# A change to a kernel

A Trainium2 kernel in raw Bass. Each change is traced through the code before it is run; then its result is given, and at the end why.

## The inputs

From the reference program:

~~~python
kernel_name = 'mk_vit_tower_d1_tok_img768_r4_ecd18a'
~~~

The reference program's inputs, by name, type and shape:

~~~text
x: float32 [2, 32, 128, 128]
L0_tok_conv_w: float32 [128, 32, 8, 8]
L0_tok_conv_b: float32 [128]
L0_tok_ln1_g: float32 [2, 128]
L0_tok_ln1_b: float32 [2, 128]
L0_tok_qkv_w: float32 [2, 128, 1536]
L0_tok_out_w: float32 [2, 512, 128]
L0_tok_out_b: float32 [2, 128]
L0_tok_ln2_g: float32 [2, 128]
L0_tok_ln2_b: float32 [2, 128]
L0_tok_ff1_w: float32 [2, 128, 512]
L0_tok_ff1_b: float32 [2, 512]
L0_tok_ff2_w: float32 [2, 512, 128]
L0_tok_ff2_b: float32 [2, 128]
L0_tok_lnf_g: float32 [128]
L0_tok_lnf_b: float32 [128]
L0_tok_head_w: float32 [128, 192]
L0_tok_head_b: float32 [192]
L0_attn_W_qkv: float32 [192, 576]
L0_attn_W_out: float32 [192, 192]
L0_attn_b_out: float32 [192]
L0_ffn_w_fc: float32 [768, 192]
L0_ffn_b_fc: float32 [768]
L0_ffn_w_proj: float32 [192, 768]
L0_ffn_b_proj: float32 [192]
L0_ffn_alpha_e: float32 [3]
L0_ffn_alpha_r: float32 [3]
~~~

## The kernel

This version passes the check below. Parts that the changes do not touch are left out, as marked.

~~~python
from contextlib import ExitStack
import numpy as np
import concourse.bass as bass
from concourse import mybir
F32 = mybir.dt.float32
F32R = mybir.dt.float32r
ALU = mybir.AluOpType
ACT = mybir.ActivationFunctionType
AX_X = mybir.AxisListType.X
P = 128
IMAGES, LAYERS = 2, 2
CHANNELS, SIDE, PATCH = 32, 128, 8
TOKENS = (SIDE // PATCH) ** 2
TILES = TOKENS // P
D = 128
KCONV = CHANNELS * PATCH * PATCH // P
HEADS, DH = 8, 64
INNER = HEADS * DH
PAIRS = INNER // P
FF = 512
FC = FF // P
# ... lines 22 to 27 stand in the diff
EMBED, RATIO = (96, 144, 192), (2, 3, 4)
MIX = len(EMBED) * len(RATIO)
SEG = 48
HSEG, ESEG = HMAX // SEG, E // SEG
EPS_LN, EPS_Z = 1e-5, 1e-6
STEPS = IMAGES * LAYERS
COL = {}
for _name, _n in (("conv_b", 1), ("ln1_g", LAYERS), ("ln1_b", LAYERS), ("ln2_g", LAYERS), ("ln2_b", LAYERS),
                  ("ff1_b", LAYERS * FC), ("lnf_g", 1), ("lnf_b", 1), ("b_fc", HC)):
    COL[_name] = (sum(n for _, n in COL.values()), _n)
NCOL = sum(n for _, n in COL.values())
# ... lines 39 to 43 left out
CONV_AT = (0, 1, 4, 8, 12, KCONV)
CONV_PIECES = len(CONV_AT) - 1
def build(nc, small, embed0, patches1, qkv_w, rest_w, rows, mix, fc_w, proj_w, head_w, aqkv_w, aout_w, out):
    with ExitStack() as ctx:
        def sb(name, shape, dt=F32):
            return ctx.enter_context(nc.sbuf_tensor(name, shape, dt))
        def sem(name):
            return ctx.enter_context(nc.semaphore(name))
        def sems(name):
            return [sem(f"{name}{i}") for i in range(IMAGES)]
        def per_image(name, shape):
# ... lines 55 to 83 stand in the diff
        headw = sb("headw", [P, E])
        aoutw = sb("aoutw", [EC, ECH, E])
# ... lines 86 to 94 stand in the diff
        fcb = sb("fcb", [P, HC])
        projb = sb("projb", [P, E])
# ... lines 97 to 100 left out
        def ff2w(l, c):
            at = PAIRS * D + FF + c * D
# ... lines 103 to 109 left out
        mv = per_image("mv", [P, TILES, 2])
        var = per_image("var", [P, TILES])
        rstd = per_image("rstd", [P, TILES])
# ... lines 113 to 119 stand in the diff
        rksum = per_image("rksum", [P, PAIRS])
        ktok = shared("ktok", [P, TILES, INNER])
        vtok = shared("vtok", [P, TILES, INNER])
# ... lines 123 to 126 left out
        qn = shared("qn", [P, TILES, INNER])
        qT = shared("qT", [P, TILES, INNER])
        ctxbd = shared("ctxbd", [P, PAIRS, P])
        cw = shared("cw", [P, PAIRS, D])
        hid = shared("hid", [P, FC, TOKENS])
# ... lines 132 to 146 stand in the diff
        SB_, CB = bank[6], bank[7]
        FF2, FF2_LAST = KB, VB
        HB = [KB[0], SB_]
        T3, T4 = [KB[1], KB[0]], [SB_, CB]
        FB = [[SB_, CB, KB[0]], [KB[0], KB[1], SB_]]
        loaded = {n: sem(f"loaded_{n}") for n in (
# ... lines 153 to 155 left out
        consts_set = sem("consts_set")
        alpha_ready = sem("alpha_ready")
        mix_psum = sem("mix_psum")
# ... lines 159 to 165 left out
        stats_done, mv_done, var_ready, rstd_ready, xn_ready, turned, yT_ready, yT_hi_ready, yT_lo_ready = (
            sems(n) for n in ("stats_done", "mv_done", "var_ready", "rstd_ready", "xn_ready", "turned", "yT_ready",
                              "yT_hi_ready", "yT_lo_ready"))
# ... lines 169 to 171 left out
        yT3_hi0_ready = sem("yT3_hi0_ready")
# ... lines 173 to 180 left out
        h_ready, hb_ready, h2_ready, outs_ready = (
            sems(n) for n in ("h_ready", "hb_ready", "h2_ready", "outs_ready"))
# ... lines 183 to 195 stand in the diff
            return 2 * l + 1
        LNF, LN3, LN4 = 2 * LAYERS, 2 * LAYERS + 1, 2 * LAYERS + 2
        block = ctx.enter_context(nc.Block())
        @block.sync
        def _(sp):
            half = KCONV // 2
            for j in range(CONV_PIECES):
                at = slice(CONV_AT[j], CONV_AT[j + 1])
# ... lines 204 to 229 left out
        def _(pe):
# ... lines 231 to 241 left out
            def weight_left(dst, left, right, low_ready, chunks=1, stages=("high", "low")):
                return split_product([(0, 0), (1, 0), (0, 1)], dst, left, right, low_ready, chunks, stages)
            def weight_right(dst, left, right, low_ready, chunks=1, stages=("high", "low")):
                return split_product([(0, 0), (0, 1), (1, 0)], dst, left, right, low_ready, chunks, stages)
# ... lines 246 to 261 left out
            def turn_norm(i, n, dst):
                pe.wait_ge(xn_ready[i], n + 1)
                for t in range(TILES):
# ... lines 265 to 272 stand in the diff
                pe.wait_ge(yT_hi_ready[i], LN1(l) + 1)
                for b in range(2):
                    for c in range(2):
                        at = INNER + (2 * b + c) * P
# ... lines 277 to 355 left out
                mm.then_inc(ff2_done[i], 1)
            def mix_fc_masks():
# ... lines 358 to 366 stand in the diff
                    mm = nc.tensor.matmul(KB[1][:, at:at + ESEG + 1], mask_h[:, c * P:(c + 1) * P], alpha_eseg[:],
                                          start=True, stop=True)
                mm.then_inc(mix_psum, 1)
            def head(i):
                pe.wait_ge(loaded["head"], 16)
                pe.wait_ge(yT_ready[i], LNF + 1)
                for t in range(TILES):
# ... lines 374 to 389 stand in the diff
                    pe.wait_ge(x_new[1], LAYERS)
                if i == 0:
                    pe.wait_ge(x_mid[1], LAYERS)
# ... lines 393 to 454 stand in the diff
                if i and first == 0:
                    pe.wait_ge(outs_ready[0], TILES)
                for c in range(first, last):
                    pe.wait_ge(hid3_ready, HC * i + c + 1)
# ... lines 459 to 503 left out
            turn_norm(1, LN2(1), QB[0])
            ff1(1, 1)
            turn_norm(0, LN3, T3)
# ... lines 507 to 531 stand in the diff
            for g in range(3):
                fc3(1, g)
            proj3(1, 0, HC)
        @block.vector
        def _(dve):
            def norm_stats(i, n, src, width, ready, count):
                dve.wait_ge(ready, count)
                for t in range(TILES):
                    nc.vector.bn_stats(stats[i][:, t, :], src[:, t, 0:width]).then_inc(stats_done[i], 1)
                for t in range(TILES):
                    dve.wait_ge(stats_done[i], TILES * n + t + 1)
                    nc.vector.bn_aggr(mv[i][:, t, :], stats[i][:, t, :]).then_inc(mv_done[i], 1)
                dve.wait_ge(mv_done[i], TILES * (n + 1))
                nc.vector.tensor_scalar(var[i][:], mv[i][:, :, 1], EPS_LN, None, ALU.add).then_inc(var_ready[i], 1)
            def norm_apply(i, n, src, width):
                dve.wait_ge(rstd_ready[i], n + 1)
                for t in range(TILES):
                    last = nc.vector.tensor_scalar(xn[i][:, t, 0:width], src[:, t, 0:width], mv[i][:, t, 0:1],
                                                   rstd[i][:, t:t + 1], ALU.subtract, ALU.mult)
                last.then_inc(xn_ready[i], 1)
            def norm_out_hi(i, n, bankof, g, b):
                dve.wait_ge(turned[i], n + 1)
                nc.vector.tensor_scalar(yT_hi[i][:], bankof[:, 0:TOKENS], g, b, ALU.mult,
                                        ALU.add).then_inc(yT_hi_ready[i], 1)
            def norm_out_lo(i, n):
                dve.wait_ge(yT_ready[i], n + 1)
                dve.wait_ge(yT_hi_ready[i], n + 1)
                nc.vector.tensor_tensor(yT_lo[i][:], yT[i][:], yT_hi[i][:].bitcast(F32),
# ... lines 560 to 572 stand in the diff
            def x_from_embedding(i, bankof):
                dve.wait_ge(emb_turned[i], 1)
# ... lines 575 to 621 left out
            def add_ff(l, i, banks):
                dve.wait_ge(ff2_done[i], l + 1)
                dve.wait_ge(xb_ready[i], 2 * l + 2)
                for t in range(TILES):
                    last = nc.vector.tensor_tensor(x[i][:, t, :], banks[t][:, 0:D], xb[i][:, t, :], ALU.add)
                last.then_inc(x_new[i], 1)
            def bias_row(name):
                return rows_sb[:, ROW[name]:ROW[name] + E].unsqueeze(1).to_broadcast([P, TILES, E])
            def h_from_head(i):
                dve.wait_ge(head_done, i + 1)
                dve.wait_ge(loaded["rows"], 16)
# ... lines 633 to 675 stand in the diff
                nc.vector.tensor_tensor(h[i][:].rearrange("p t e -> p (t e)"), VB[1][:, 0:TILES * E],
                                        hb[i][:].rearrange("p t e -> p (t e)"), ALU.add).then_inc(h2_ready[i], 1)
            def add_ff3(i):
                dve.wait_ge(hb_ready[i], 2)
                for t in range(TILES):
                    dve.wait_ge(proj_done, TILES * i + t + 1)
                    nc.vector.tensor_tensor(outs[i][:, t, :], QB[t][:, 0:E], hb[i][:, t, :],
                                            ALU.add).then_inc(outs_ready[i], 1)
# ... lines 684 to 689 stand in the diff
            nc.vector.tensor_scalar(alpha_mask_e[:], mask_e, alpha_e, alpha_r, ALU.mult, ALU.mult).then_inc(alpha_ready, 1)
            nc.vector.tensor_scalar(alpha_eseg[:, 0:ESEG], mask_eseg, alpha_e, alpha_r, ALU.mult, ALU.mult)
            nc.vector.tensor_scalar(alpha_eseg[:, ESEG:], ones[0:MIX, 0:1], alpha_e, alpha_r,
                                    ALU.mult, ALU.mult).then_inc(alpha_ready, 1)
            x_from_embedding(0, KB[1])
            norm_stats(0, LN1(0), x[0], D, x_ready[0], 1)
            def qkv0_low_part(n):
                at = slice((1, 0, 2)[n] * INNER, ((1, 0, 2)[n] + 1) * INNER)
# ... lines 698 to 745 left out
            norm_apply(0, LN3, h[0], E)
            norm_out3(0, LN3, T3)
            add_ff(1, 1, FF2_LAST)
# ... lines 749 to 780 stand in the diff
            norm_out3(1, LN4, T4)
            add_ff3(0)
            add_ff3(1)
        @block.scalar
        def _(act):
            def embedding_bias(i, bankof):
                act.wait_ge(conv_done, i + 1)
                nc.scalar.activation(embT[i][:], bankof[:, 0:TOKENS], ACT.Identity,
# ... lines 789 to 795 stand in the diff
                act.wait_ge(mix_psum, 2)
                nc.scalar.activation(proj_mix[:].rearrange("p c s -> p (c s)"), KB[1][:, 0:HC * (ESEG + 1)],
                                     ACT.Copy).then_inc(mix_copied, 1)
            def norm_out(i, n, bankof, g, b):
                act.wait_ge(turned[i], n + 1)
                if n != LNF:
                    act.wait_ge(yT_hi_ready[i], n + 1)
                nc.scalar.activation(yT[i][:], bankof[:, 0:TOKENS], ACT.Identity, bias=b,
# ... lines 804 to 815 stand in the diff
                for c in range(PAIRS):
# ... lines 817 to 820 left out
            def q_exp(l, i, t):
                act.wait_ge(qsub_ready[i], TILES * l + t + 1)
                nc.scalar.activation(q[i][:, t, :], q[i][:, t, :], ACT.Exp).then_inc(qexp_ready[i], 1)
# ... lines 824 to 835 left out
            def q_to_sbuf(l, i, t):
                act.wait_ge(q_turned[i], TILES * l + t + 1)
                nc.scalar.activation(qT[i][:, t, :], QB[t][:], ACT.Copy).then_inc(qT_odd_ready[i], 1)
            def gelu(l, i):
                for c in range(FC):
                    act.wait_ge(ff1_done[i], 2 * l + c // 2 + 1)
                    src = (SB_ if c < 2 else CB)
# ... lines 843 to 858 stand in the diff
                    act.wait_ge(fc_done, HC // 2 * i + hc // 2 + 1)
                    src = FB[i][hc // 2]
                    nc.scalar.activation(hid3[i][:, hc, :], src[:, (hc % 2) * TOKENS:(hc % 2 + 1) * TOKENS],
                                         ACT.Gelu_apprx_tanh, bias=fcb[:, hc:hc + 1]).then_inc(hid3_ready, 1)
            copy_fc_masks()
            act.wait_ge(loaded["small"], 16)
# ... lines 865 to 872 left out
            for s in range(STEPS):
# ... lines 874 to 902 left out
                if s == 0:
                    act.wait_ge(loaded["qkv1"], 16)
                    for third in (1, 0, 2):
                        at = slice(third * INNER, (third + 1) * INNER)
                        weight_high_part("qkv1", qkvw[1][:, at], qkvw_parts[1][0][:, at])
            copy_proj_masks()
            norm_out(1, LN2(1), QB[0], col("ln2_g", 1), col("ln2_b", 1))
            gelu(1, 1)
# ... lines 911 to 927 stand in the diff
        def _(pool):
# ... lines 929 to 931 left out
            def norm_out_lo(i, n):
                pool.wait_ge(yT_ready[i], n + 1)
                pool.wait_ge(yT_hi_ready[i], n + 1)
# ... lines 935 to 942 left out
            def normalise_q(l, i, t):
                pool.wait_ge(rqsum_ready[i], TILES * l + t + 1)
                nc.gpsimd.tensor_tensor(qn[i][:, t, :].rearrange("p (h d) -> p h d", h=HEADS),
                                        q[i][:, t, :].rearrange("p (h d) -> p h d", h=HEADS),
                                        rqsum[i][:, t, :].unsqueeze(2).to_broadcast([P, HEADS, DH]),
                                        ALU.mult).then_inc(qn_ready[i], 1)
            def add_bias3(i, which, row, ready):
                pool.wait_ge(ready, 1)
                nc.gpsimd.tensor_tensor(hb[i][:], h[i][:], row.unsqueeze(1).to_broadcast([P, TILES, E]),
                                        ALU.add).then_inc(hb_ready[i], 1)
# ... lines 953 to 966 stand in the diff
                for c in range(HC):
                    view = projw[:, c, :].rearrange("p (s n) -> p s n", n=SEG)
                    last = nc.gpsimd.tensor_tensor(view, view,
                                                   proj_mix[:, c, 0:ESEG].unsqueeze(2).to_broadcast([P, ESEG, SEG]),
                                                   ALU.mult)
                last.then_inc(mixed_weights, 1)
            def weight_low_part(name, n, raw, hi, lo):
                pool.wait_ge(split_hi[name], n)
                nc.gpsimd.tensor_tensor(lo, raw, hi.bitcast(F32), ALU.subtract).then_inc(split_lo[name], 1)
# ... lines 976 to 983 left out
            for s in range(STEPS):
# ... lines 985 to 1002 left out
                    add_bias(i, "out_b", l, x_new[i], l)
# ... lines 1004 to 1010 stand in the diff
                if s == 1:
# ... lines 1012 to 1016 left out
                if s == 0:
                    weight_low_part("ff1_0", 1, ff1w_all(0), ff1w_parts[0][0][:], ff1w_parts[0][1][:])
# ... lines 1019 to 1025 stand in the diff
            mix_proj()
            rsqrt(1, LN3)
            rsqrt(0, LN4)
            add_bias3(0, "b_proj", projb[:], h2_ready[0])
            add_bias3(1, "b_out", rows_sb[:, ROW["b_out"]:ROW["b_out"] + E], h_ready[1])
            rsqrt(1, LN4)
# ... lines 1032 to 1037 stand in the diff
    a = {k: np.asarray(v) for k, v in inputs.items()}
    T = "L0_tok_"
# ... lines 1040 to 1044 left out
    patches1 = _chunks(xt[1], P)
    cols = [a[T + "conv_b"][None]]
# ... lines 1047 to 1054 stand in the diff
    rest = [np.concatenate([_chunks(a[T + "out_w"][l], P).reshape(P, -1), a[T + "ff1_w"][l],
                            _chunks(a[T + "ff2_w"][l], P).reshape(P, -1)], axis=1) for l in range(LAYERS)]
    mask_h = np.array([[u < r * e for u in range(HMAX)] for e in EMBED for r in RATIO], np.float32)
    mask_e = np.array([[u < e for u in range(E)] for e in EMBED for r in RATIO], np.float32)
    alpha_e = np.repeat(a["L0_ffn_alpha_e"], len(RATIO))[:, None]
    alpha_r = np.tile(a["L0_ffn_alpha_r"], len(EMBED))[:, None]
# ... lines 1061 to 1069 stand in the diff
    nc = bacc.Bacc("TRN2", target_bir_lowering=False, num_devices=1)
    args = {k: nc.dram_tensor(f"in_{k}", v.shape, F32, kind="ExternalInput").ap() for k, v in host.items()}
# ... lines 1072 to 1076 left out
~~~

## The check

Each version is built for the chip and then run in the instruction-level simulator with its race detector on. The run must end, and the outputs must be finite and agree with the reference within bounds. A version can fail by a data race, a semaphore race, a deadlock, NaN or inf, wrong values, a read of memory that it has not written, or a refusal by the build. The simulator fills memory that was never written with NaN and refuses most reads of bytes that still belong to an earlier tile.

## Change 1, to the kernel above

~~~diff
--- before.py
+++ after.py
@@ -22,6 +22,9 @@
 E = 192
 EC = 96
 ECH = E // EC
+EA, EB = 128, 64
+HG = 6
+KVW = EC + HG
 H3, D3 = 12, 16
 HMAX = 768
 HC = HMAX // P
@@ -55,29 +58,29 @@
             return [sb(f"{name}{i}", shape) for i in range(IMAGES)]
         def shared(name, shape):
             return [sb(name, shape)] * IMAGES
-        small_sb = sb("small_sb", [P, P + EC + NCOL])
+        small_sb = sb("small_sb", [P, P + KVW + NCOL])
         ident = small_sb[:, 0:P]
-        headmask = small_sb[0:EC, P:P + EC]
+        headmask = small_sb[0:EC, P:P + KVW]
         def col(name, n=0, parts=P):
-            at = P + EC + COL[name][0] + n
+            at = P + KVW + COL[name][0] + n
             return small_sb[0:parts, at:at + 1]
         embed_sb = sb("embed_sb", [P, KCONV, D + TOKENS])
         patches1_sb = sb("patches1_sb", [P, KCONV, TOKENS])
         spare = embed_sb[:].rearrange("p c n -> p (c n)")
         qkvw = [sb("qkvw0", [P, 3 * INNER]), spare[:, 0:3 * INNER]]
-        aqkvw = spare[0:EC, 3 * INNER:3 * INNER + ECH * 3 * E].rearrange("p (c n) -> p c n", c=ECH)
+        aqkvw = spare[:, 3 * INNER:3 * INNER + ECH * 3 * E].rearrange("p (c n) -> p c n", c=ECH)
         fc_at = 3 * INNER + ECH * 3 * E
-        fcw_raw = spare[0:EC, fc_at:fc_at + ECH * HMAX].rearrange("p (c n) -> p c n", c=ECH)
+        fcw_raw = spare[:, fc_at:fc_at + ECH * HMAX].rearrange("p (c n) -> p c n", c=ECH)
         def parts(name, shape):
             return sb(f"{name}_hi", shape, F32R), sb(f"{name}_lo", shape, F32R)
         qkvw_parts = [parts(f"qkvw{l}", [P, 3 * INNER]) for l in range(LAYERS)]
         ff1w_parts = [parts(f"ff1w{l}", [P, FF]) for l in range(LAYERS)]
-        aqkvw_parts = parts("aqkvw", [EC, ECH, 3 * E])
-        fcw_parts = parts("fcw", [EC, ECH, HMAX])
+        aqkvw_parts = parts("aqkvw", [P, ECH, 3 * E])
+        fcw_parts = parts("fcw", [P, ECH, HMAX])
         restw = [sb(f"restw{l}", [P, PAIRS * D + FF + FC * D]) for l in range(LAYERS)]
         rows_sb = sb("rows_sb", [P, NROW])
-        mix_sb = sb("mix_sb", [MIX, HMAX + E + HSEG + ESEG + 2])
-        mix_at = np.cumsum([0, HMAX, E, HSEG, ESEG, 1, 1])
+        mix_sb = sb("mix_sb", [MIX, HMAX + E + EB + HSEG + ESEG + 2])
+        mix_at = np.cumsum([0, HMAX, E + EB, HSEG, ESEG, 1, 1])
         mask_h, mask_e, mask_hseg, mask_eseg, alpha_e, alpha_r = (
             mix_sb[:, int(a):int(b)] for a, b in zip(mix_at[:-1], mix_at[1:]))
         projw_raw = sb("projw_raw", [P, HC, E])
@@ -86,9 +89,9 @@
         ones = sb("ones", [P, E])
         minus_half = sb("minus_half", [P, TILES])
         alpha = sb("alpha", [MIX, P])
-        alpha_mask_e = sb("alpha_mask_e", [MIX, E])
+        alpha_mask_e = sb("alpha_mask_e", [MIX, E + EB])
         alpha_eseg = sb("alpha_eseg", [MIX, ESEG + 1])
-        fc_mix = sb("fc_mix", [EC, ECH, HSEG])
+        fc_mix = sb("fc_mix", [P, ECH, HSEG])
         proj_mix = sb("proj_mix", [P, HC, ESEG + 1])
         fcw = fcw_raw
         projw = projw_raw
@@ -113,7 +116,8 @@
         xn = per_image("xn", [P, TILES, E])
         yT = per_image("yT", [P, TOKENS])
         yT_hi, yT_lo = (list(z) for z in zip(*(parts(f"yT{i}", [P, TOKENS]) for i in range(IMAGES))))
-        yT3_hi, yT3_lo = (list(z) for z in zip(*(parts(f"yT3_{i}", [EC, ECH, TOKENS]) for i in range(IMAGES))))
+        yT3_hi, yT3_lo = (list(z) for z in zip(*(parts(f"yT3_{i}", [P, TOKENS]) for i in range(IMAGES))))
+        yT3_rest = [sb(f"yT3_rest{i}", [P, TOKENS], F32R) for i in range(IMAGES)]
         nkmax = per_image("nkmax", [P, PAIRS])
         kexp = shared("kexp", [P, PAIRS, TOKENS])
         ksum = per_image("ksum", [P, PAIRS])
@@ -132,15 +136,14 @@
         qk3m = [b[:, :, 0:2 * E] for b in q]
         qk3e = [b[:].rearrange("p c t -> p (c t)").rearrange("p (t n) -> p t n", t=TILES)[:, :, 0:2 * E] for b in kexp]
         qk3 = [b[:, :, 0:2 * E] for b in ktok]
-        v3 = [b[:, :, 0:E] for b in vtok]
-        qks3 = [b[:, :, 0:E] for b in qT]
-        qz3 = [b[:, :, 0:E] for b in qn]
+        v3 = per_image("v3", [P, TILES, ECH, KVW])
+        att3 = [b[:, :, 0:E] for b in qn]
         hid3 = [patches1_sb[:, HC * i:HC * (i + 1), :] for i in range(IMAGES)]
-        kv3 = per_image("kv3", [EC, ECH, EC])
+        kv3 = per_image("kv3", [EC, ECH, KVW])
         den3 = per_image("den3", [P, TILES, H3])
         z3 = per_image("z3", [P, TILES, H3])
-        qzT3 = per_image("qzT3", [EC, ECH, TOKENS])
-        cw3 = per_image("cw3", [EC, ECH, E])
+        qT3 = per_image("qT3", [EC, ECH, TOKENS])
+        attT3 = per_image("attT3", [EC, ECH, TOKENS])
         outs = per_image("outs", [P, TILES, E])
         bank = [ctx.enter_context(nc.psum_tensor(f"bank{i}", [P, 512], F32)) for i in range(8)]
         KB, QB, VB = bank[0:2], bank[2:4], bank[4:6]
@@ -183,13 +186,12 @@
         stored = sem("stored")
         head_done, qk3_done, v3_done, qk3m_ready, qk3e_ready, qk3_ready, v3_ready = (
             sem(n) for n in ("head_done", "qk3_done", "v3_done", "qk3m_ready", "qk3e_ready", "qk3_ready", "v3_ready"))
-        kv3_done, kv3_ready, qks3_ready, den3_sum, den3_ready, z3_ready, qz3_ready = (
-            sem(n) for n in ("kv3_done", "kv3_ready", "qks3_ready", "den3_sum", "den3_ready",
-                             "z3_ready", "qz3_ready"))
-        ksum3_done = sem("ksum3_done")
-        cw3_done, cw3_ready, qz3_turned, qzT3_ready, out3_done, fc_done, hid3_ready, proj_done = (
-            sem(n) for n in ("cw3_done", "cw3_ready", "qz3_turned", "qzT3_ready", "out3_done", "fc_done",
-                             "hid3_ready", "proj_done"))
+        kv3_done, kv3_ready, q3_turned, qT3_ready, num3_done, den3_ready, z3_ready, att3_ready = (
+            sem(n) for n in ("kv3_done", "kv3_ready", "q3_turned", "qT3_ready", "num3_done", "den3_ready",
+                             "z3_ready", "att3_ready"))
+        att3_turned, attT3_ready, out3_done, fc_done, hid3_ready, proj_done = (
+            sem(n) for n in ("att3_turned", "attT3_ready", "out3_done", "fc_done", "hid3_ready", "proj_done"))
+        lo_rest_cleared = sem("lo_rest_cleared")
         def LN1(l):
             return 2 * l
         def LN2(l):
@@ -265,8 +267,8 @@
                     if n <= LNF:
                         mm = nc.tensor.transpose(dst[:, t * P:(t + 1) * P], xn[i][:, t, 0:D], ident)
                     else:
-                        for c in range(ECH):
-                            mm = nc.tensor.transpose(dst[c][0:EC, t * P:(t + 1) * P], xn[i][:, t, c * EC:(c + 1) * EC], ident)
+                        mm = nc.tensor.transpose(dst[0][:, t * P:(t + 1) * P], xn[i][:, t, 0:EA], ident)
+                        mm = nc.tensor.transpose(dst[1][0:EB, t * P:(t + 1) * P], xn[i][:, t, EA:E], ident)
                 mm.then_inc(turned[i], 1)
             def qkv_k(l, i):
                 pe.wait_ge(split_lo[f"qkv{l}"], 1)
@@ -358,9 +360,9 @@
                 pe.wait_ge(loaded["mix"], 16)
                 pe.wait_ge(alpha_ready, 3)
                 for c in range(ECH):
-                    nc.tensor.matmul(SB_[0:EC, c * HSEG:(c + 1) * HSEG], alpha_mask_e[:, c * EC:(c + 1) * EC],
+                    nc.tensor.matmul(SB_[:, c * HSEG:(c + 1) * HSEG], alpha_mask_e[:, c * P:(c + 1) * P],
                                      mask_hseg, start=True, stop=True)
-                nc.tensor.matmul(SB_[:, 128:128 + E], alpha[:], mask_e, start=True, stop=True).then_inc(mix_psum, 1)
+                nc.tensor.matmul(SB_[:, 128:128 + E], alpha[:], mask_e[:, 0:E], start=True, stop=True).then_inc(mix_psum, 1)
             def mix_proj_masks():
                 for c in range(HC):
                     at = c * (ESEG + 1)
@@ -374,16 +376,26 @@
                     mm = nc.tensor.matmul(HB[i][:, t * E:(t + 1) * E], yT[i][:, t * P:(t + 1) * P], headw[:],
                                           start=True, stop=True)
                 mm.then_inc(head_done, 1)
+            def rows192_right(dst, i, t, n, at, stages, low_ready):
+                left_hi = yT3_hi[i][:, t * P:(t + 1) * P]
+                left_lo = yT3_lo[i][:, t * P:(t + 1) * P]
+                left_rest = yT3_rest[i][:, t * P:(t + 1) * P]
+                if "high" in stages:
+                    nc.tensor.matmul(dst, left_hi, aqkvw_parts[0][:, 0, at], start=True, stop=False)
+                    nc.tensor.matmul(dst, left_hi, aqkvw_parts[1][:, 0, at], start=False, stop=False)
+                if "low" in stages:
+                    pe.wait_ge(*low_ready)
+                    nc.tensor.matmul(dst, left_lo, aqkvw_parts[0][:, 0, at], start=False, stop=False)
+                    nc.tensor.matmul(dst, left_rest, aqkvw_parts[0][:, 1, at], start=False, stop=False)
+                    return nc.tensor.matmul(dst, left_rest, aqkvw_parts[1][:, 1, at], start=False, stop=True)
             def qkv3(i):
                 pe.wait_ge(split_lo["aqkv"], ECH)
-                pe.wait_ge(yT_hi_ready[i], LN3)
+                pe.wait_ge(lo_rest_cleared, 2)
                 pe.wait_ge(yT3_hi0_ready, i + 1)
                 for stage in ("high", "low"):
                     for t in range(TILES):
-                        mm = weight_right(QB[t][:, 0:2 * E],
-                                          lambda part, c: (yT3_hi, yT3_lo)[part][i][:, c, t * P:(t + 1) * P],
-                                          lambda part, c: aqkvw_parts[part][:, c, 0:2 * E],
-                                          (yT_lo_ready[i], LN3), ECH, stages=(stage,))
+                        mm = rows192_right(QB[t][:, 0:2 * E], i, t, LN3, slice(0, 2 * E), (stage,),
+                                           (yT_lo_ready[i], LN3))
                         if stage == "low":
                             mm.then_inc(qk3_done, 1)
                 if i == 0:
@@ -393,62 +405,68 @@
                 else:
                     pe.wait_ge(h2_ready[0], 1)
                 for t in range(TILES):
-                    weight_right(VB[t][:, 0:E],
-                                 lambda part, c: (yT3_hi, yT3_lo)[part][i][:, c, t * P:(t + 1) * P],
-                                 lambda part, c: aqkvw_parts[part][:, c, 2 * E:3 * E],
-                                 (yT_lo_ready[i], LN3), ECH).then_inc(v3_done, 1)
-            def k3_over_tokens(i):
+                    rows192_right(VB[t][:, 0:E], i, t, LN3, slice(2 * E, 3 * E), ("high", "low"),
+                                  (yT_lo_ready[i], LN3)).then_inc(v3_done, 1)
+            def context3(i):
                 pe.wait_ge(qk3_ready, TILES * i + TILES)
-                for t in range(TILES):
-                    nc.tensor.matmul(KB[1][:, 0:E], ones[:, 0:P], qk3[i][:, t, E:2 * E],
-                                     start=(t == 0), stop=False)
-                nc.tensor.matmul(KB[1][:, 0:E], ones[0:1, 0:P], ones[0:1, 0:E],
-                                 start=False, stop=True).then_inc(ksum3_done, 1)
-            def context3(i):
                 pe.wait_ge(v3_ready, TILES * i + TILES)
+                pe.wait_ge(consts_set, 5)
                 for c in range(ECH):
                     for t in range(TILES):
-                        mm = nc.tensor.matmul(KB[0][0:EC, c * EC:(c + 1) * EC], v3[i][:, t, c * EC:(c + 1) * EC],
-                                              qk3[i][:, t, E + c * EC:E + (c + 1) * EC],
+                        mm = nc.tensor.matmul(KB[0][0:EC, c * KVW:(c + 1) * KVW],
+                                              qk3[i][:, t, E + c * EC:E + (c + 1) * EC], v3[i][:, t, c, :],
                                               start=(t == 0), stop=(t == TILES - 1))
                 mm.then_inc(kv3_done, 1)
-            def context_out3(i):
-                pe.wait_ge(loaded["aout"], 16)
-                pe.wait_ge(kv3_ready, i + 1)
-                for c in range(ECH):
-                    mm = nc.tensor.matmul(VB[0][0:EC, c * E:(c + 1) * E], kv3[i][:, c, :], aoutw[:, c, :],
-                                          start=True, stop=True)
-                mm.then_inc(cw3_done, 1)
             def turn_q3(i):
-                pe.wait_ge(qz3_ready, i + 1)
+                pe.wait_ge(qk3_ready, TILES * i + TILES)
                 for t in range(TILES):
                     for c in range(ECH):
                         at = c * TOKENS + t * P
-                        mm = nc.tensor.transpose(QB[0][0:EC, at:at + P], qz3[i][:, t, c * EC:(c + 1) * EC], ident)
-                mm.then_inc(qz3_turned, 1)
+                        mm = nc.tensor.transpose(QB[0][0:EC, at:at + P], qk3[i][:, t, c * EC:(c + 1) * EC], ident)
+                mm.then_inc(q3_turned, 1)
+            def numerators3(i):
+                pe.wait_ge(kv3_ready, 2 * (i + 1))
+                pe.wait_ge(qT3_ready, i + 1)
+                for t in range(TILES):
+                    for c in range(ECH):
+                        at = (t * ECH + c) * KVW
+                        mm = nc.tensor.matmul(KB[1][:, at:at + KVW], qT3[i][:, c, t * P:(t + 1) * P], kv3[i][:, c, :],
+                                              start=True, stop=True)
+                mm.then_inc(num3_done, 1)
+            def turn_att3(i):
+                pe.wait_ge(att3_ready, i + 1)
+                for t in range(TILES):
+                    for c in range(ECH):
+                        at = c * TOKENS + t * P
+                        mm = nc.tensor.transpose(VB[0][0:EC, at:at + P], att3[i][:, t, c * EC:(c + 1) * EC], ident)
+                mm.then_inc(att3_turned, 1)
             def attend3(i, t):
                 if t == 0:
-                    pe.wait_ge(cw3_ready, i + 1)
-                    pe.wait_ge(qzT3_ready, i + 1)
+                    pe.wait_ge(loaded["aout"], 16)
+                    pe.wait_ge(attT3_ready, i + 1)
                 for c in range(ECH):
-                    mm = nc.tensor.matmul(VB[1][:, t * E:(t + 1) * E], qzT3[i][:, c, t * P:(t + 1) * P],
-                                          cw3[i][:, c, :], start=(c == 0), stop=(c == ECH - 1))
+                    mm = nc.tensor.matmul(VB[1][:, t * E:(t + 1) * E], attT3[i][:, c, t * P:(t + 1) * P],
+                                          aoutw[:, c, :], start=(c == 0), stop=(c == ECH - 1))
                 if t == TILES - 1:
                     mm.then_inc(out3_done, 1)
             def fc3(i, g):
                 if g == 0:
                     pe.wait_ge(split_lo["fc"], ECH)
-                    pe.wait_ge(yT_hi_ready[i], LN4)
                     pe.wait_ge(yT3_hi0_ready, IMAGES + i + 1)
                 if g == 0 and i == 0:
                     pe.wait_ge(yT_lo_ready[i], LN4)
                 dst = FB[i][g]
                 for j in range(2):
                     hc = 2 * g + j
-                    mm = weight_left(dst[:, j * TOKENS:(j + 1) * TOKENS],
-                                     lambda part, c: fcw_parts[part][:, c, hc * P:(hc + 1) * P],
-                                     lambda part, c: (yT3_hi, yT3_lo)[part][i][:, c, :],
-                                     (yT_lo_ready[i], LN4), ECH)
+                    at = slice(hc * P, (hc + 1) * P)
+                    out_ = dst[:, j * TOKENS:(j + 1) * TOKENS]
+                    nc.tensor.matmul(out_, fcw_parts[0][:, 0, at], yT3_hi[i][:], start=True, stop=False)
+                    nc.tensor.matmul(out_, fcw_parts[1][:, 0, at], yT3_hi[i][:], start=False, stop=False)
+                    if g == 0 and j == 0:
+                        pe.wait_ge(yT_lo_ready[i], LN4)
+                    nc.tensor.matmul(out_, fcw_parts[0][:, 0, at], yT3_lo[i][:], start=False, stop=False)
+                    nc.tensor.matmul(out_, fcw_parts[0][:, 1, at], yT3_rest[i][:], start=False, stop=False)
+                    mm = nc.tensor.matmul(out_, fcw_parts[1][:, 1, at], yT3_rest[i][:], start=False, stop=True)
                 mm.then_inc(fc_done, 1)
             def proj3(i, first, last):
                 pe.wait_ge(mixed_weights, 2)
@@ -507,25 +525,25 @@
             ff2(1, 1, FF2_LAST)
             qkv3(0)
             turn_norm(1, LNF, CB)
-            k3_over_tokens(0)
+            turn_q3(0)
+            context3(0)
             head(1)
-            context3(0)
-            turn_q3(0)
-            context_out3(0)
-            attend3(0, 0)
+            numerators3(0)
             turn_norm(1, LN3, T3)
-            attend3(0, 1)
+            turn_att3(0)
+            for t in range(TILES):
+                attend3(0, t)
             qkv3(1)
             turn_norm(0, LN4, T4)
-            k3_over_tokens(1)
+            turn_q3(1)
             context3(1)
             fc3(0, 0)
-            context_out3(1)
-            turn_q3(1)
+            numerators3(1)
             fc3(0, 1)
+            turn_att3(1)
+            fc3(0, 2)
             for t in range(TILES):
                 attend3(1, t)
-            fc3(0, 2)
             proj3(0, 0, 4)
             turn_norm(1, LN4, T4)
             proj3(0, 4, HC)
@@ -560,13 +578,13 @@
                                         ALU.subtract).then_inc(yT_lo_ready[i], 1)
             def norm_out3(i, n, banks):
                 dve.wait_ge(turned[i], n + 1)
-                nc.vector.tensor_copy(yT3_hi[i][:, 0, :], banks[0][0:EC, 0:TOKENS]).then_inc(yT3_hi0_ready, 1)
+                nc.vector.tensor_copy(yT3_hi[i][:], banks[0][:, 0:TOKENS]).then_inc(yT3_hi0_ready, 1)
                 dve.wait_ge(yT3_hi0_ready, IMAGES * (n - LN3) + i + 1)
-                nc.vector.tensor_tensor(yT3_lo[i][:, 0, :], banks[0][0:EC, 0:TOKENS], yT3_hi[i][:, 0, :].bitcast(F32),
+                nc.vector.tensor_tensor(yT3_lo[i][:], banks[0][:, 0:TOKENS], yT3_hi[i][:].bitcast(F32),
                                         ALU.subtract)
                 dve.wait_ge(yT_hi_ready[i], n)
-                nc.vector.tensor_tensor(yT3_lo[i][:, 1, :], banks[1][0:EC, 0:TOKENS], yT3_hi[i][:, 1, :].bitcast(F32),
-                                        ALU.subtract).then_inc(yT_lo_ready[i], 1)
+                nc.vector.tensor_tensor(yT3_rest[i][EB:P, :], banks[1][0:EB, 0:TOKENS],
+                                        yT3_rest[i][0:EB, :].bitcast(F32), ALU.subtract).then_inc(yT_lo_ready[i], 1)
             def weight_low_part(name, n, raw, hi, lo):
                 dve.wait_ge(split_hi[name], n)
                 nc.vector.tensor_tensor(lo, raw, hi.bitcast(F32), ALU.subtract).then_inc(split_lo[name], 1)
@@ -633,43 +651,43 @@
                 nc.vector.tensor_tensor(h[i][:], HB[i][:, 0:TILES * E].rearrange("p (t e) -> p t e", t=TILES),
                                         bias_row("head_b"), ALU.add).then_inc(h_ready[i], 1)
             def phi3_min(i, t):
-                dve.wait_ge(qk3_done, TILES * i + t + 1)
-                nc.vector.tensor_scalar(qk3m[i][:, t, :], QB[t][:, 0:2 * E], 0.0, None,
+                dve.wait_ge(qk3e_ready, TILES * i + t + 1)
+                nc.vector.tensor_scalar(qk3m[i][:, t, :], qk3e[i][:, t, :], 1.0, None,
                                         ALU.min).then_inc(qk3m_ready, 1)
-            def phi3_sum(i, t):
-                dve.wait_ge(qk3e_ready, TILES * i + t + 1)
-                nc.vector.scalar_tensor_tensor(out=qk3[i][:, t, :], in0=QB[t][:, 0:2 * E], scalar=0.0,
-                                               in1=qk3e[i][:, t, :], op0=ALU.max, op1=ALU.add).then_inc(qk3_ready, 1)
-            def q3_times_k_sum(i):
-                dve.wait_ge(ksum3_done, i + 1)
-                nc.vector.tensor_tensor(qks3[i], qk3[i][:, :, 0:E],
-                                        KB[1][:, 0:E].unsqueeze(1).to_broadcast([P, TILES, E]),
-                                        ALU.mult).then_inc(qks3_ready, 1)
-            def k3_denominator(i):
-                dve.wait_ge(qks3_ready, i + 1)
-                nc.vector.tensor_reduce(den3[i][:],
-                                        qks3[i].rearrange("p t (h d) -> p t h d", d=D3),
-                                        AX_X, ALU.add).then_inc(den3_sum, 1)
+            def phi3_max(i, t):
+                dve.wait_ge(qk3m_ready, TILES * i + t + 1)
+                nc.vector.scalar_tensor_tensor(out=qk3[i][:, t, :], in0=QB[t][:, 0:2 * E], scalar=1.0,
+                                               in1=qk3m[i][:, t, :], op0=ALU.add, op1=ALU.max).then_inc(qk3_ready, 1)
+            def kv3_masked(i):
+                dve.wait_ge(kv3_done, i + 1)
+                kv = KB[0][0:EC, 0:ECH * KVW].rearrange("p (c e) -> p c e", c=ECH)
+                nc.vector.tensor_tensor(kv3[i][:, :, 0:EC], kv[:, :, 0:EC],
+                                        headmask[:, 0:EC].unsqueeze(1).to_broadcast([EC, ECH, EC]),
+                                        ALU.mult).then_inc(kv3_ready, 1)
+                nc.vector.scalar_tensor_tensor(out=kv3[i][:, :, EC:KVW], in0=kv[:, :, EC:KVW], scalar=1.0,
+                                               in1=headmask[:, EC:KVW].unsqueeze(1).to_broadcast([EC, ECH, HG]),
+                                               op0=ALU.add, op1=ALU.mult).then_inc(kv3_ready, 1)
+            def num3(i):
+                return KB[1][:, 0:TILES * ECH * KVW].rearrange("p (n e) -> p n e", e=KVW)
             def z3_from_denominator(i):
-                dve.wait_ge(den3_sum, i + 1)
-                nc.vector.tensor_scalar(den3[i][:], den3[i][:], EPS_Z, None, ALU.add).then_inc(den3_ready, 1)
+                dve.wait_ge(num3_done, i + 1)
+                nc.vector.tensor_scalar(den3[i][:].rearrange("p t (c h) -> p (t c) h", c=ECH), num3(i)[:, :, EC:KVW],
+                                        EPS_Z, None, ALU.add).then_inc(den3_ready, 1)
                 dve.wait_ge(den3_ready, i + 1)
                 nc.vector.reciprocal(z3[i][:], den3[i][:]).then_inc(z3_ready, 1)
             def z3_apply(i):
                 dve.wait_ge(z3_ready, i + 1)
-                nc.vector.tensor_tensor(qz3[i].rearrange("p t (h d) -> p t h d", d=D3), qk3_q(i),
-                                        z3[i][:].unsqueeze(3).to_broadcast([P, TILES, H3, D3]), ALU.mult).then_inc(qz3_ready, 1)
-            def qk3_q(i):
-                return qk3[i][:, :, 0:E].rearrange("p t (h d) -> p t h d", d=D3)
-            def kv3_masked(i):
-                dve.wait_ge(kv3_done, i + 1)
-                nc.vector.tensor_tensor(kv3[i][:], KB[0][0:EC, 0:ECH * EC].rearrange("p (c e) -> p c e", c=ECH),
-                                        headmask.unsqueeze(1).to_broadcast([EC, ECH, EC]),
-                                        ALU.mult).then_inc(kv3_ready, 1)
+                for t in range(TILES):
+                    last = nc.vector.tensor_tensor(
+                        att3[i][:, t, :].rearrange("p (c h d) -> p c h d", c=ECH, d=D3),
+                        num3(i)[:, ECH * t:ECH * (t + 1), 0:EC].rearrange("p c (h d) -> p c h d", d=D3),
+                        z3[i][:, t, :].rearrange("p (c h) -> p c h", c=ECH).unsqueeze(3).to_broadcast([P, ECH, HG, D3]),
+                        ALU.mult)
+                last.then_inc(att3_ready, 1)
             def q3_to_sbuf(i):
-                dve.wait_ge(qz3_turned, i + 1)
-                nc.vector.tensor_copy(qzT3[i][:].rearrange("p c t -> p (c t)"),
-                                      QB[0][0:EC, 0:ECH * TOKENS]).then_inc(qzT3_ready, 1)
+                dve.wait_ge(q3_turned, i + 1)
+                nc.vector.tensor_copy(qT3[i][:].rearrange("p c t -> p (c t)"),
+                                      QB[0][0:EC, 0:ECH * TOKENS]).then_inc(qT3_ready, 1)
             def add_attention3(i):
                 dve.wait_ge(out3_done, i + 1)
                 dve.wait_ge(hb_ready[i], 1)
@@ -684,6 +702,10 @@
             nc.vector.memset(ones[:], 1.0).then_inc(consts_set, 1)
             nc.vector.memset(minus_half[:], -0.5).then_inc(consts_set, 1)
             nc.vector.memset(ctxbd[0][:], 0.0).then_inc(consts_set, 1)
+            for i in range(IMAGES):
+                nc.vector.memset(v3[i][:, :, :, EC:KVW], 1.0).then_inc(consts_set, 1)
+            nc.vector.memset(aqkvw_parts[1][EB:P, 1, :].bitcast(F32), 0.0).then_inc(lo_rest_cleared, 1)
+            nc.vector.memset(fcw_parts[1][EB:P, 1, :].bitcast(F32), 0.0).then_inc(lo_rest_cleared, 1)
             dve.wait_ge(loaded["mix"], 16)
             dve.wait_ge(consts_set, 1)
             nc.vector.tensor_scalar(alpha[:], ones[0:MIX, 0:P], alpha_e, alpha_r, ALU.mult, ALU.mult).then_inc(alpha_ready, 1)
@@ -749,32 +771,25 @@
             norm_stats(1, LNF, x[1], D, x_new[1], LAYERS)
             for t in range(TILES):
                 phi3_min(0, t)
+                phi3_max(0, t)
             norm_apply(1, LNF, x[1], D)
-            for t in range(TILES):
-                phi3_sum(0, t)
-            q3_times_k_sum(0)
-            k3_denominator(0)
+            kv3_masked(0)
             h_from_head(1)
+            norm_stats(1, LN3, h[1], E, h_ready[1], 1)
             z3_from_denominator(0)
             z3_apply(0)
-            kv3_masked(0)
-            norm_stats(1, LN3, h[1], E, h_ready[1], 1)
             norm_apply(1, LN3, h[1], E)
             norm_out3(1, LN3, T3)
             add_attention3(0)
             norm_stats(0, LN4, h[0], E, h2_ready[0], 1)
             for t in range(TILES):
                 phi3_min(1, t)
+                phi3_max(1, t)
             norm_apply(0, LN4, h[0], E)
-            for t in range(TILES):
-                phi3_sum(1, t)
             norm_out3(0, LN4, T4)
-            q3_times_k_sum(1)
-            k3_denominator(1)
             kv3_masked(1)
             z3_from_denominator(1)
             z3_apply(1)
-            q3_to_sbuf(1)
             add_attention3(1)
             norm_stats(1, LN4, h[1], E, h2_ready[1], 1)
             norm_apply(1, LN4, h[1], E)
@@ -789,7 +804,7 @@
                                      bias=col("conv_b")).then_inc(embT_ready[i], 1)
             def copy_fc_masks():
                 act.wait_ge(mix_psum, 1)
-                nc.scalar.activation(fc_mix[:].rearrange("p c s -> p (c s)"), SB_[0:EC, 0:ECH * HSEG],
+                nc.scalar.activation(fc_mix[:].rearrange("p c s -> p (c s)"), SB_[:, 0:ECH * HSEG],
                                      ACT.Copy).then_inc(mix_copied, 1)
                 nc.scalar.activation(projb[:], SB_[:, 128:128 + E], ACT.Copy).then_inc(mix_copied, 1)
             def copy_proj_masks():
@@ -804,12 +819,12 @@
                                      scale=g).then_inc(yT_ready[i], 1)
             def norm_out3_hi1(i, n, banks):
                 act.wait_ge(turned[i], n + 1)
-                nc.scalar.activation(yT3_hi[i][:, 1, :], banks[1][0:EC, 0:TOKENS],
+                nc.scalar.activation(yT3_rest[i][0:EB, :], banks[1][0:EB, 0:TOKENS],
                                      ACT.Copy).then_inc(yT_hi_ready[i], 1)
             def q3_to_sbuf(i):
-                act.wait_ge(qz3_turned, i + 1)
-                nc.scalar.activation(qzT3[i][:].rearrange("p c t -> p (c t)"),
-                                     QB[0][0:EC, 0:ECH * TOKENS], ACT.Copy).then_inc(qzT3_ready, 1)
+                act.wait_ge(q3_turned, i + 1)
+                nc.scalar.activation(qT3[i][:].rearrange("p c t -> p (c t)"),
+                                     QB[0][0:EC, 0:ECH * TOKENS], ACT.Copy).then_inc(qT3_ready, 1)
             def weight_high_part(name, raw, hi):
                 nc.scalar.activation(hi, raw, ACT.Copy).then_inc(split_hi[name], 1)
             def k_exp(l, i):
@@ -843,16 +858,17 @@
                     nc.scalar.activation(hid[i][:, c, :], src[:, (c % 2) * TOKENS:(c % 2 + 1) * TOKENS], ACT.Gelu,
                                          bias=col("ff1_b", l * FC + c)).then_inc(hid_ready[i], 1)
             def phi3_exp(i, t):
-                act.wait_ge(qk3m_ready, TILES * i + t + 1)
-                nc.scalar.activation(qk3e[i][:, t, :], qk3m[i][:, t, :], ACT.Exp).then_inc(qk3e_ready, 1)
+                act.wait_ge(qk3_done, TILES * i + t + 1)
+                nc.scalar.activation(qk3e[i][:, t, :], QB[t][:, 0:2 * E], ACT.Exp).then_inc(qk3e_ready, 1)
             def v3_to_sbuf(i):
                 for t in range(TILES):
                     act.wait_ge(v3_done, TILES * i + t + 1)
-                    nc.scalar.activation(v3[i][:, t, :], VB[t][:, 0:E], ACT.Copy).then_inc(v3_ready, 1)
-            def context3_to_sbuf(i):
-                act.wait_ge(cw3_done, i + 1)
-                nc.scalar.activation(cw3[i][:].rearrange("p c e -> p (c e)"), VB[0][0:EC, 0:ECH * E],
-                                     ACT.Copy).then_inc(cw3_ready, 1)
+                    nc.scalar.activation(v3[i][:, t, :, 0:EC], VB[t][:, 0:E].rearrange("p (c e) -> p c e", c=ECH),
+                                         ACT.Copy).then_inc(v3_ready, 1)
+            def att3_to_sbuf(i):
+                act.wait_ge(att3_turned, i + 1)
+                nc.scalar.activation(attT3[i][:].rearrange("p c t -> p (c t)"), VB[0][0:EC, 0:ECH * TOKENS],
+                                     ACT.Copy).then_inc(attT3_ready, 1)
             def gelu3(i, first, last):
                 act.wait_ge(mixed_weights, 1)
                 for hc in range(first, last):
@@ -911,17 +927,19 @@
             norm_out3_hi1(0, LN3, T3)
             for t in range(TILES):
                 phi3_exp(0, t)
+            v3_to_sbuf(0)
             norm_out(1, LNF, CB, col("lnf_g"), col("lnf_b"))
-            v3_to_sbuf(0)
             q3_to_sbuf(0)
-            context3_to_sbuf(0)
             norm_out3_hi1(1, LN3, T3)
+            att3_to_sbuf(0)
             for t in range(TILES):
                 phi3_exp(1, t)
             v3_to_sbuf(1)
             norm_out3_hi1(0, LN4, T4)
-            context3_to_sbuf(1)
-            gelu3(0, 0, HC)
+            q3_to_sbuf(1)
+            gelu3(0, 0, 4)
+            att3_to_sbuf(1)
+            gelu3(0, 4, HC)
             norm_out3_hi1(1, LN4, T4)
             gelu3(1, 0, HC)
         @block.gpsimd
@@ -953,14 +971,14 @@
             def mix_biases():
                 pool.wait_ge(mix_copied, 3)
                 pool.wait_ge(loaded["rows"], 16)
-                b_fc = small_sb[:, P + EC + COL["b_fc"][0]:P + EC + COL["b_fc"][0] + HC]
+                b_fc = small_sb[:, P + KVW + COL["b_fc"][0]:P + KVW + COL["b_fc"][0] + HC]
                 nc.gpsimd.tensor_tensor(fcb[:], proj_mix[:, :, ESEG], b_fc, ALU.mult)
                 nc.gpsimd.tensor_tensor(projb[:], projb[:], rows_sb[:, ROW["b_proj"]:ROW["b_proj"] + E],
                                         ALU.mult).then_inc(mixed_weights, 1)
             def mix_fc(c):
                 pool.wait_ge(loaded["fc"], 16)
                 view = fcw[:, c, :].rearrange("p (s n) -> p s n", n=SEG)
-                nc.gpsimd.tensor_tensor(view, view, fc_mix[:, c, :].unsqueeze(2).to_broadcast([EC, HSEG, SEG]),
+                nc.gpsimd.tensor_tensor(view, view, fc_mix[:, c, :].unsqueeze(2).to_broadcast([P, HSEG, SEG]),
                                         ALU.mult).then_inc(fc_mixed, 1)
             def mix_proj():
                 pool.wait_ge(loaded["proj"], 16)
@@ -1004,7 +1022,7 @@
                 if s == 1:
                     qkv1_low_part(1)
                 if s == 3:
-                    weight_low_part("aqkv", 1, aqkvw[:, 1, :], aqkvw_parts[0][:, 1, :], aqkvw_parts[1][:, 1, :])
+                    weight_low_part("aqkv", 1, aqkvw[0:EB, 1, :], aqkvw_parts[0][0:EB, 1, :], aqkvw_parts[1][0:EB, 1, :])
                 if s == 2:
                     mix_fc(0)
                 rsqrt(1 - i, LN1((s + 1) // 2))
@@ -1019,7 +1037,7 @@
             rsqrt(1, LN2(1))
             rsqrt(0, LN3)
             add_bias(1, "ff2_b", 1, x_mid[1], LAYERS)
-            weight_low_part("fc", 2, fcw[:, 1, :], fcw_parts[0][:, 1, :], fcw_parts[1][:, 1, :])
+            weight_low_part("fc", 2, fcw[0:EB, 1, :], fcw_parts[0][0:EB, 1, :], fcw_parts[1][0:EB, 1, :])
             rsqrt(1, LNF)
             add_bias3(0, "b_out", rows_sb[:, ROW["b_out"]:ROW["b_out"] + E], h_ready[0])
             mix_biases()
@@ -1032,6 +1050,8 @@
             add_bias3(1, "b_proj", projb[:], h2_ready[1])
 def _chunks(w, rows):
     return np.ascontiguousarray(w.reshape(w.shape[0] // rows, rows, w.shape[1]).transpose(1, 0, 2))
+def _rows192(w):
+    return np.stack([w[0:EA], np.concatenate([w[EA:E], w[EA:E]])], axis=1)
 def kernel(**inputs):
     import concourse.bacc as bacc
     from concourse.bass_utils import run_bass_kernel_spmd
@@ -1047,8 +1067,9 @@
     cols += [a[T + n] for n in ("ln1_g", "ln1_b", "ln2_g", "ln2_b")]
     cols += [a[T + "ff1_b"].reshape(LAYERS * FC, P), a[T + "lnf_g"][None], a[T + "lnf_b"][None],
              a["L0_ffn_b_fc"].reshape(HC, P)]
-    headmask = np.zeros((P, EC), np.float32)
-    headmask[:EC] = np.kron(np.eye(EC // D3, dtype=np.float32), np.ones((D3, D3), np.float32))
+    headmask = np.zeros((P, KVW), np.float32)
+    headmask[:EC, :EC] = np.kron(np.eye(HG, dtype=np.float32), np.ones((D3, D3), np.float32))
+    headmask[:EC, EC:] = np.kron(np.eye(HG, dtype=np.float32), np.ones((D3, 1), np.float32))
     small = np.concatenate([np.eye(P, dtype=np.float32), headmask, np.concatenate(cols).T], axis=1)
     rows = np.concatenate([a[T + "out_b"].reshape(-1), a[T + "ff2_b"].reshape(-1), a[T + "head_b"],
                            a["L0_attn_b_out"], a["L0_ffn_b_proj"]])[None]
@@ -1061,9 +1082,9 @@
     host = {
         "small": small, "embed0": embed0, "patches1": patches1,
         "qkv_w": a[T + "qkv_w"], "rest_w": np.stack(rest), "rows": rows,
-        "mix": np.concatenate([mask_h, mask_e, mask_h[:, ::SEG], mask_e[:, ::SEG], alpha_e, alpha_r], axis=1),
-        "fc_w": _chunks(a["L0_ffn_w_fc"].T, EC), "proj_w": _chunks(a["L0_ffn_w_proj"].T, P),
-        "head_w": a[T + "head_w"], "aqkv_w": _chunks(a["L0_attn_W_qkv"], EC),
+        "mix": np.concatenate([mask_h, mask_e, mask_e[:, EA:], mask_h[:, ::SEG], mask_e[:, ::SEG], alpha_e, alpha_r], axis=1),
+        "fc_w": _rows192(a["L0_ffn_w_fc"].T), "proj_w": _chunks(a["L0_ffn_w_proj"].T, P),
+        "head_w": a[T + "head_w"], "aqkv_w": _rows192(a["L0_attn_W_qkv"]),
         "aout_w": _chunks(a["L0_attn_W_out"], EC),
     }
     host = {k: np.ascontiguousarray(v) for k, v in host.items()}
~~~

### Trace

1. Hunks, in order.
- Constants: EA=128, EB=64, HG=6, KVW=102.
- Buffers: `small_sb` widened; `aqkvw`, `fcw`, `fc_mix` and their parts go to 128 partitions; `mask_e` and `alpha_mask_e` to 256 columns.
- `yT3_hi`/`yT3_lo` become [128,256], with a new `yT3_rest`. New `v3`, `att3`, `kv3` [96,2,102], `qT3`, `attT3`.
- Semaphores are renamed; `lo_rest_cleared` is new.
- PE: transposes split 128+64; `rows192_right`; `context3` yields k^T[v|1]; new `turn_q3`, `numerators3`, `turn_att3`, `attend3`; `fc3` unrolled; new order.
- DVE: `norm_out3`, phi, kv and z code, memsets, order. ACT: exp first, copies, order. Pool: 64-row low parts. Host: `_rows192`, masks.

2. Does host data match the tiles? `_rows192` gives [128,2,n]; chunk 1 is w[128:192] twice. `mix` is 768+192+64+16+4+1+1, which equals the tile and `mix_at`. Columns 128:256 of `mask_e` repeat 128:192, so `fc_mix[:,1,:]` scales the duplicate rows alike. `small` is P+KVW+NCOL; `col` and `b_fc` both moved. `spare` needs 1536+1152+1536=4224 of 6144 floats. The load lines are left out. The shapes agree.

3. Is the split product right? `yT3_rest` rows 0:64 hold hi of features 128..191 (ACT) and rows 64:128 hold lo (DVE). Times W_hi duplicated, this gives hi·Whi+lo·Whi. Times `parts[1][:,1]`, whose rows 64:128 are zeroed, it gives hi·Wlo. Chunk 0 has its three products, so all six terms are present.

4. Is every byte of those operands written? `memset(aqkvw_parts[1][EB:P, 1, :]...)` covers the lower half and Pool writes `[0:EB, 1, :]`, disjoint. `qkv3` waits `lo_rest_cleared` for 2; `fc3` comes later on PE, so its memset is covered as well. The high parts and chunk 0 low parts lie in omitted lines. Nothing printed leaves a hole.

5. `qkv3` dropped `yT_hi_ready`. Is `yT3_rest[0:64]` ordered? It is read only after `yT_lo_ready[i] >= 5`. DVE increments that after `dve.wait_ge(yT_hi_ready[i], n)`, with n=5: four layer norms plus ACT's copy, since LNF skips hi. Transitive order holds. For LN4 the value is 6, and `fc3(1,0)` waits it before the lo and rest products. `yT3_hi0_ready` counts 1,2,3,4, all by DVE.

6. Legality in `norm_out3`: in0 is PSUM at partition 0, in1 SBUF at partition 0, out at partition 64 with 64 rows. Only one SBUF tensor input exists, so the Trainium skill's quadrant hang between two SBUF inputs does not arise; one PSUM input also meets its PSUM rule. `z3_apply` has three free dims (c,h,d) per t; in0 strides are 102,16,1. `num3` ends at column 408, inside a bank.

7. Is the arithmetic kept? phi = max(x+1, min(exp x,1)): for x<0 exp x exceeds x+1, for x>0 x+1 exceeds 1. The removed `ones[0:1]` matmul added 1 to the k sum; now `(kv+1)*headmask` on columns 96:102 does so. The per-head denominator is then column 96+h of the same product; `den3` order t,(c h) matches n=2t+c. The division now precedes `aoutw`, which is equivalent.

8. Semaphores and `v3`: its ones columns take `consts_set` from 3 to 5, all on DVE; `context3` waits 5 and `v3_ready` 2, then 4. `kv3_ready` rises by two per image, waited at 2 and 4. `qT3_ready` comes only from ACT, as the DVE `q3_to_sbuf(1)` call is gone.

9. PSUM for image 0. `turn_q3(0)` writes bank 2 after `qk3_ready>=2`; that follows `phi3_max`, which follows ACT's exp, so both readers are finished. `context3(0)` writes bank 0 and `numerators3(0)` bank 1; their last readers were LN3's evacuations, covered by `yT_lo_ready[0]>=5`. `turn_norm(1,LN3,T3)` rewrites banks 1 and 0: it waits `xn_ready[1]>=6`, from a `norm_apply` placed after `kv3_masked(0)` and `z3_apply(0)` on DVE. `turn_att3(0)` writes bank 4, whose `v3_to_sbuf(0)` reads ended before `context3(0)`. Bank 5 likewise.

10. Image 1. `qkv3(1)` overwrites bank 2 after `qT3_ready>=1`, and banks 4 and 5 after `attT3_ready` and `h2_ready[0]`. `turn_norm(0,LN4,T4)` takes banks 6 and 7; `h_from_head(1)` precedes its `norm_apply`, and `head(1)` waited `yT_ready[1]` for bank 7. `fc3(0,2)` writes bank 0 after `kv3_ready>=4`. `turn_norm(1,LN4,T4)` rewrites banks 6 and 7 after `proj3(0,0,4)` saw `hid3_ready` 4, so gelu is done with them. `fc3(1,0)` on bank 0 follows `hid3_ready` 6; `fc3(1,1)` on bank 1 follows `att3_ready>=2`.

11. Shared SBUF. `qk3` (ktok) is rewritten by `phi3_max(1)` only after `qk3_done>=3`, which PE signals after `turn_q3(0)` and `context3(0)`; the Trainium skill says matmuls complete in program order. `qk3e` (kexp) for image 1 follows the same signal, and PE had waited for DVE's `qk3_ready>=2`. `att3` (qn) for image 1 follows `num3_done>=2`, after `turn_att3(0)`.

12. Deadlock by heads of queues. ACT: exp(0), v3(0), LNF, q3(0), LN3 hi, att3(0). PE: qkv3(0), turn LNF, turn_q3, context3, head, numerators, turn LN3, turn_att3, attend. DVE: phi(0), apply LNF, kv mask, head, stats, z, apply LN3. Each wait points to an earlier entry. Second half: gelu3(0,0..3) needs `fc_done` 2, issued before `turn_att3(1)`; att3(1) then feeds `attend3(1)`; gelu 4..5 needs `fc3(0,2)`, issued before attend. Pool's `rsqrt(1,LN3)` needs only earlier DVE stats. No cycle.

13. Space: `v3` adds 3264 bytes, `attT3` over `cw3` 1024, the masks about 600; `yT3` saves 2048. Net growth is near 2.9 KB; the total cannot be formed from the printed lines.

14. Weighing: no fault closed against the version. The riskiest new access is `yT3_rest`, two halves by two engines, closed by `dve.wait_ge(yT_hi_ready[i], n)` before the increment of `yT_lo_ready`. Residual risks are the F32 memset into F32R parts and omitted lines. The forecast is a pass.

Verdict before the run: it passes the check (chance of passing: 80 in 100).

### Result

The version passed the check. It also gave the right result on a Trainium2 chip.

## Why change 1 passed

A near version failed with a data race:

~~~text
PsumBankConflict: PSUM bank conflict (core 0): PE WRITE(bank6) and the earlier DVE READ(bank6) both use PSUM bank 6, partitions 0-31, and nothing orders them: the earlier instruction is DVE instruction #217 and engine PE is only synchronized with DVE instructions through #216.
Prior Instruction I-1311 : DVE TensorTensor wait:S[yT3_hi0_ready]>=3 out=[dt.float32r@yT3_0_lo_set:[[256, 128], [1, 256]]] in=[dt.float32@bank6_set:[[512, 128], [1, 256]], dt.float32@yT3_0_hi_set:[[256, 128], [1, 256]]] op=AluOpType.subtract 
[cut]
~~~

From that version to this one:

~~~diff
--- before.py
+++ after.py
@@ -454,4 +454,6 @@
                     pe.wait_ge(split_lo["fc"], ECH)
                     pe.wait_ge(yT3_hi0_ready, IMAGES + i + 1)
+                if g == 0 and i == 0:
+                    pe.wait_ge(yT_lo_ready[i], LN4)
                 dst = FB[i][g]
                 for j in range(2):
~~~

The easiest place to break is `fc3(0,0)`. Its output `FB[0][0]` is `SB_`, bank 6, and `T4` is `[SB_, CB]`, so the LN4 transposes of image 0 lie in that same bank. In `norm_out3`, DVE reads bank 6 twice: the `tensor_copy` that increments `yT3_hi0_ready` to 3, then the subtract into `yT3_lo`. The subtract carries no increment of its own; the later subtract into `yT3_rest` increments `yT_lo_ready`.

In the passing version, `if g == 0 and i == 0:` with `pe.wait_ge(yT_lo_ready[i], LN4)` holds PE until the count is 6, before any matmul. This line also stood in the kernel before the change.

Without it, PE has waited only for `yT3_hi0_ready` at 3, and the two `yT3_hi` products go into bank 6 before the wait under `if g == 0 and j == 0`. The message shows this: PE is synchronized through #216, likely the copy, and conflicts with #217, the subtract. The PE instruction is cut; it is likely the first `fc3(0,0)` matmul.

The rule is the Trainium skill's PSUM rule: two engines must not touch one bank and quadrant at once. The near version on a chip: not run. For image 1, `fc3(1,0)` writes bank 0, so its late wait is enough there.

The trace in hindsight. The forecast was right. Steps 9 and 10 decided it by following the banks, but step 10 covers `turn_norm(0,LN4,T4)` and later `fc3` calls without pairing `fc3(0,0)` with DVE's second read of bank 6. For LN4, step 5 names the `yT_lo_ready` wait only for data of `fc3(1,0)`. The place the near version breaks was therefore not closed. The pass settles the F32 memset into bitcast F32R parts and the space that step 13 could not total. Steps 2 and 4 rested partly on left-out load and high-part lines.

To carry over. When matmuls are moved ahead of a wait on their low operand, check whether their output bank still holds data that another engine reads after the semaphore already waited for; the wait may protect the bank as well as the operand.
